# A change to a kernel

A Trainium2 kernel in raw Bass. Each change is traced through the code before it is run; then its result is given, and at the end why.

## The inputs

From the reference program:

~~~python
kernel_name = 'mk_xattn_seq_d2_seqx_r2_ca45b9'
~~~

The reference program's inputs, by name, type and shape:

~~~text
x: float32 [8, 512, 512]
ctx_1024: float32 [8, 512, 512]
L0_xattn_Wq: float32 [512, 512]
L0_xattn_Wk: float32 [512, 512]
L0_xattn_Wv: float32 [512, 512]
L1_xattn_gq: float32 [512]
L1_xattn_bq: float32 [512]
L1_xattn_gkv: float32 [512]
L1_xattn_bkv: float32 [512]
L1_xattn_Wq: float32 [512, 512]
L1_xattn_Wkv: float32 [512, 1024]
L1_xattn_Wproj: float32 [512, 512]
L1_xattn_bproj: float32 [512]
L1_xattn_gm: float32 [512]
L1_xattn_bm: float32 [512]
L1_xattn_W1: float32 [512, 2048]
L1_xattn_b1: float32 [2048]
L1_xattn_W2: float32 [2048, 512]
L1_xattn_b2: float32 [512]
~~~

## The kernel

This version passes the check below. Parts that the changes do not touch are left out, as marked.

~~~python
import numpy as np
import concourse.bass as bass
from concourse import mybir
F32 = mybir.dt.float32
F32R = mybir.dt.float32r
ACT = mybir.ActivationFunctionType
ALU = mybir.AluOpType
AX = mybir.AxisListType
P = 128
T = 512
D = 512
F = 2048
B = 8
NH = 16
DK = D // NH
FC = D // P
TC = T // P
HC = F // P
G = P // DK
# ... lines 20 to 23 left out
VW = 2 * DK + 1
CH = NH * TC
NP = B + 1
# ... lines 27 to 29 left out
NCOLS = 6 * FC + HC
# ... lines 31 to 35 left out
PRE = 6
COST = {"a": 2.0, "tg": 2.0, "ht": 2.0}
def parts_of(kind):
    return 1 if kind in COST else 4
class Plan:
    def __init__(self):
        self.ticks = 0
# ... lines 43 to 50 stand in the diff
        if u not in self.no:
            self.no[u] = len(self.units)
            self.units.append(u)
# ... lines 54 to 57 left out
    def spread(self, ticks, units, front=False, behind=False):
        todo = [(u, i, COST.get(u[0], 12.0) / parts_of(u[0])) for u in units for i in range(parts_of(u[0]))]
        places = [(t, p) for t in ticks for p in ((0,) if front else (2,) if behind else (0, 1, 2))]
        total, done, at = sum(x[2] for x in todo), 0.0, 0
        for u, i, cost in todo:
            self.unit_number(u)
# ... lines 64 to 69 stand in the diff
    def core(self, first, last, tick):
        for s in range(first, last):
            at = tick + s - first
            self.s_at[at], self.t_at[at + SHIFT], self.pv_at[at + WEIGH] = s, s, s
            self.tick_of_s[s], self.tick_of_pv[s] = at, at + WEIGH
    def build(self):
        spread = self.spread
        for t, units in enumerate(([("a", 0, c) for c in range(FC)], [("a", 1, c) for c in range(FC)],
                                   [("k", 0, 0)], [("q", 0, 0)], [("v", 0, 0), ("v", 0, 1)],
                                   [("v", 0, 2), ("v", 0, 3)])):
# ... lines 80 to 83 left out
        def keys_values(b):
            units = []
# ... lines 86 to 90 left out
        early = [("a", 2, c) for c in range(FC)]
        for b in range(6):
            early += keys_values(b)
        drained = t0 + CH + WEIGH
        spread(range(t0 + 9, drained), early)
# ... lines 96 to 108 stand in the diff
            for g in range(G):
                queries.append(("q", n, g))
# ... lines 111 to 117 stand in the diff
            return [("hid", n, 4 * group + c) for c in range(4)]
# ... lines 119 to 163 stand in the diff
NO = PLAN.no
TICKS = PLAN.ticks
def listed(pairs):
    out = {}
    for t, x in pairs:
        out.setdefault(t, []).append(x)
    return out
EVACUATED = {}
for _u in PLAN.units:
    _t, _p = PLAN.ends[_u]
    EVACUATED.setdefault((_t + (_p == 2), _p == 1), []).append(_u)
NORMS = [("y", b) for b in range(B)] + [("x", b) for b in range(B)] + [("h", n) for n in range(1, NP)]
# ... lines 176 to 184 stand in the diff
    return ("a", 2 + b if kind == "y" else 10 + b, FC - 1)
def ready(*u):
    return NO[u] + 1
def emptied(*u):
    t, p = PLAN.ends[u]
    return t + (p == 2)
def norm_ticks(kind, i):
    if kind == "y" or i and kind == "x":
        at = PLAN.end("a", (2 if kind == "y" else 10) + i, 0) - 6
        if i == 0:
            at = PRE + 1
        elif (kind, i) == ("x", 1):
# ... lines 197 to 208 stand in the diff
        a, b, c = norm_ticks(*u)
        stats += [(at, (*u, t)) for t, at in enumerate(a)]
        deviations.append((b, u))
        scales += [(at, (*u, t)) for t, at in enumerate(c)]
# ... lines 213 to 233 left out
WHOLE_LOAD = {"wk": 0, "wv": PRE + 3, "wq": PRE + 11}
WHOLE_HI = listed([(PRE + 1, "wk"), (PRE + 5, "wv"), (PRE + 14, "wq")])
WHOLE_LO = listed([(PRE + 1 + c // 2, ("wk", c)) for c in range(FC)] + [(PRE + 5 + c // 2, ("wv", c))
# ... lines 237 to 251 stand in the diff
        stored = max(PLAN.end("k", n, g), PLAN.end("q", n, g)) + 1
        heads.append((max(at - STACK_AHEAD, stored), h))
        rows.append((at + TC, h))
        at = PLAN.tick_of_pv[h * TC + TC - 1]
        places.append((at + (4 if h % G == 0 else 1), h))
    for n in range(NP):
        for g in range(G):
            at = PLAN.tick_of_pv[n * CH + g * G * TC] - 12
            values.append((max(at, max(PLAN.end("v", n, c) for c in range(TC)) + 1), (n, g)))
    for u in PLAN.units:
        if u[0] in ("k", "q", "v"):
            stores.append((PLAN.end(*u) + 1, u))
    for kind, b in STAGED[2:]:
        i = STAGE_NO[kind, b]
# ... lines 266 to 288 stand in the diff
def xattn_program(nc, x, ctx, l0wq, l0wk, l0wv, wq, wk, wv, wo, w1, w2, cols, bproj, b2, ident, out):
    def scratch(name, shape):
        return nc.dram_tensor(name, shape, F32, kind="Internal").ap()
    kd = scratch("k_scratch", (NP, D, 2, T))
    qd = scratch("q_scratch", (NP, D, 2, T))
    vd = scratch("v_scratch", (NP, G, P, TC, G * VW))
    w1d = scratch("w1_scratch", (HC, P, FC * 2 * P))
    w2d = scratch("w2_scratch", (HC, P, 2 * D))
    place = [-(-nc.sbuf_base // 64) * 64]
    def sb(name, shape, dt, at=None):
        size = 4 * int(np.prod(shape[1:]))
        if at is None:
            at = place[0]
            place[0] += -(-size // 64) * 64
        return nc.alloc_sbuf_tensor_at(name, shape, dt, offset=at)
# ... lines 304 to 316 left out
    bp_s = sb("bp_s", [P, D], F32)
    id_s = sb("id_s", [P, P], F32)
    col_s = sb("col_s", [P, NCOLS], F32)
# ... lines 320 to 330 left out
    tgt2_at = place[0]
    tgt2 = sb("tgt2", [P, TC, D], F32)
    wo_at = place[0]
    wo_s = sb("wo_s", [P, 2, FC, D], F32R)
# ... lines 335 to 340 left out
    place[0] = xres_b_at + 4 * 2 * NH * VW
    ht_at = place[0]
    ht = sb("ht", [P, TC, D], F32)
    hT_at = place[0]
    hT = sb("hT", [P, 2, FC, T], F32R)
# ... lines 346 to 356 stand in the diff
    l0wv_s = sb("l0wv_s", [P, 2, FC, D], F32R, at=oT_at)
# ... lines 358 to 369 stand in the diff
    v_out = sb("v_out", [P, 2, NH, VW], F32R, at=xres_b_at)
    xt0 = sb("xt0", [P, TC, D], F32, at=ht_at)
    wo_raw = sb("wo_raw", [P, FC, D], F32, at=ht_at)
    aT = sb("aT", [P, 2, 2, FC, T], F32R, at=g_at)
    stage = sb("stage", [P, 2, TC, D], F32, at=h_at)
# ... lines 375 to 378 left out
    ps_o = nc.alloc_psum_tensor("ps_o", [P, T], F32)
    ps_d = nc.alloc_psum_tensor("ps_d", [P, 3, T], F32)
    def bank(u):
        return ps_d[:, NO[u] % 3]
    sem = nc.alloc_semaphore
    ident_loaded = sem("ident_loaded")
    const_loaded = sem("const_loaded")
# ... lines 386 to 389 left out
    wo_loaded = sem("wo_loaded")
    piece_loaded = [sem(f"piece_loaded_{i}") for i in range(2)]
    piece_stored = [sem(f"piece_stored_{i}") for i in range(2)]
# ... lines 393 to 397 left out
    piece_split = sem("piece_split")
    wo_hi = sem("wo_hi")
    wo_split = sem("wo_split")
    unit_ready = sem("unit_ready")
    hi_ready = sem("hi_ready")
    evacuated = sem("evacuated")
# ... lines 404 to 424 left out
    o_joined = sem("o_joined")
# ... lines 426 to 431 left out
    normed = sem("normed")
    res_loaded = [sem(f"res_loaded_{i}") for i in range(2)]
# ... lines 434 to 444 stand in the diff
    def staged_src(kind, b):
        return rows(ctx if kind == "y" else x, b)
    whole_dram = {"wk": wk, "wv": wv, "wq": wq}
    whole_s = {"wk": wk_s, "wv": wv_s, "wq": wq_s}
    def piece_view(i, a):
        if i < PIECES // 2:
            return piece_out[:, i % 2].rearrange("p c (k a j) -> p c k a j", k=FC, a=2)[:, :, :, a]
# ... lines 452 to 459 stand in the diff
        return xt0 if (kind, i) == ("x", 0) else stage[:, STAGE_NO[kind, i] % 2]
    block_cm = nc.Block()
    block = block_cm.__enter__()
    @block.sync
    def _(sp):
        def load_stack(h):
# ... lines 466 to 474 left out
            for dst, src in ((q_st[0:2 * DK, k], qd[n, own]), (k_st[0:2 * DK, k], k_hi),
                             (q_st[2 * DK:KQ, k], qd[n, own, 0]), (k_st[2 * DK:KQ, k], kd[n, own, 1])):
                sp.dma_start(dst.bitcast(F32), src).then_inc(stack_loaded[k], 16)
# ... lines 478 to 482 left out
        def place_head(h):
            j, done = h % G, h // G
            q = slice(j * DK, j * DK + DK)
            sp.wait_ge(o_moved, h + 1)
            if done:
                sp.wait_ge(o_joined, done)
# ... lines 489 to 502 left out
        def store(kind, n, i):
            sp.wait_ge(evacuated, ready(kind, n, i))
# ... lines 505 to 513 left out
        def load_stage(kind, b):
            i = STAGE_NO[kind, b]
            if i >= 2:
                sp.wait_ge(unit_ready, ready(*transposed(*STAGED[i - 2])))
            sp.dma_start(stage[:, i % 2], staged_src(kind, b)).then_inc(stage_loaded[i % 2], 16)
# ... lines 519 to 523 left out
                sp.wait_ge(whole_split, i)
            sp.dma_start(whole_raw[:], whole_dram[name]).then_inc(whole_loaded, 16)
# ... lines 526 to 536 stand in the diff
            dst = w1d if i < PIECES // 2 else w2d
# ... lines 538 to 543 stand in the diff
            elif n == 1:
                for s in range(2):
                    sp.wait_ge(v_stored[s], 16 * (NP * TC // 2))
            else:
                for s in range(2):
                    sp.wait_ge(kq_stored[s], 16 * (NP * G))
            sp.dma_start(xres[n % 2][:], rows(x, n - 1)).then_inc(res_loaded[n % 2], 16)
        def store_out(n, t):
            if t < 0:
                sp.wait_ge(evacuated, ready("y2", n, 15))
                sp.dma_start(rows(out, n - 1), xres[n % 2][:]).then_inc(out_stored[n % 2], 16)
            else:
                sp.wait_ge(evacuated, ready("y2", n, 12 + t))
                sp.dma_start(rows(out, n - 1)[:, t], xres[n % 2][:, t]).then_inc(out_stored[n % 2], 16)
# ... lines 558 to 560 left out
        sp.dma_start(xt0[:], rows(x, 0)).then_inc(x0_loaded, 16)
        sp.dma_start(l0wq_raw[:], l0wq).then_inc(l0_loaded["l0wq"], 16)
        sp.dma_start(l0wv_raw[:], l0wv).then_inc(l0_loaded["l0wv"], 16)
        sp.dma_start(col_s[:], cols).then_inc(const_loaded, 16)
        sp.dma_start(bp_s[:], bproj.partition_broadcast(P)).then_inc(const_loaded, 16)
        sp.dma_start(b2_s[:], b2.partition_broadcast(P)).then_inc(const_loaded, 16)
        for tick in range(TICKS):
# ... lines 568 to 573 left out
            for h in PLACES.get(tick, []):
                place_head(h)
            for n, g in VALUES.get(tick, []):
# ... lines 577 to 582 stand in the diff
                load_stage(kind, b)
            if tick == PRE:
# ... lines 585 to 588 left out
            for i in range(PIECES):
                if tick == piece_tick(i) - 3:
                    load_piece(i)
# ... lines 592 to 598 stand in the diff
        sp.wait_ge(out_stored[(last - 1) % 2], 16 * (last // 2))
    @block.tensor
    def _(pe):
        def transposes(u, src):
            for t in range(TC):
                ins = nc.tensor.transpose(bank(u)[:, t * P:t * P + P], src(t), id_s[:])
            ins.then_inc(unit_ready, 1)
        def part(kind, n, c, i):
            u = (kind, n, c)
            if i == 0 and NO[u] >= 3:
                pe.wait_ge(evacuated, NO[u] - 2)
            if kind == "a":
                if n in (1, 10):
                    src = xt0
                else:
                    src = stage[:, (STAGE_NO["y", max(0, n - 2)] if n < 10 else STAGE_NO["x", n - 10]) % 2]
                if c == 0:
# ... lines 616 to 619 left out
                    else:
                        pe.wait_ge(normed, NORM_NO["y" if n < 10 else "x", (n - 2) % B] + 1)
                transposes(u, lambda t: src[:, t, c * P:c * P + P])
                return
            if kind == "tg":
                pe.wait_ge(o_joined, c + 1)
# ... lines 626 to 632 left out
            if kind in ("k", "q", "v"):
                act = (1 if kind == "q" else 0) if n == 0 else (9 if kind == "q" else 1) + n
                if c == 0:
                    pe.wait_ge(evacuated, ready("a", act, i))
                src = aT[:, act % 2]
# ... lines 638 to 645 left out
                if kind == "v":
                    lhs, rhs = [src[:, a, i, c * P:c * P + P] for a in range(2)], [w[:, b, i] for b in range(2)]
# ... lines 648 to 674 stand in the diff
                ins.then_inc(unit_ready, 1)
        def fill(tick, at):
            for kind, n, c, i in PLAN.fill.get((tick, at), []):
                part(kind, n, c, i)
        pe.wait_ge(ident_loaded, 16)
        for tick in range(TICKS):
# ... lines 681 to 706 left out
            if s is not None:
                h, c = divmod(s, TC)
                group = h // G
# ... lines 710 to 718 left out
                for m, src in enumerate((p_hi, p_lo)):
                    ins = nc.tensor.matmul(ps_o[0:VW], v_s[:, group % 2, c, h % G], src[:, c],
# ... lines 721 to 724 left out
    def _(act):
        def plain(u, dst, src):
            act.wait_ge(unit_ready, NO[u] + 1)
            act.activation(dst, src, ACT.Identity).then_inc(hi_ready, 1)
        def affine(u, dst, gain, bias, c):
            act.wait_ge(unit_ready, NO[u] + 1)
# ... lines 731 to 733 left out
        def evacuate(kind, n, c):
            u = (kind, n, c)
            if kind == "a":
# ... lines 737 to 739 left out
                else:
                    if n == 2 and c == 0:
                        act.wait_ge(const_loaded, 48)
# ... lines 743 to 745 left out
            elif kind in ("k", "q"):
# ... lines 747 to 749 left out
                plain(u, kq_out[:, j % 2, 0], bank(u))
            elif kind == "v":
                j = V_NO[u]
# ... lines 753 to 777 stand in the diff
                act.wait_ge(ln_shift, no + 1)
# ... lines 779 to 785 stand in the diff
            ins = act.activation(dst[:, t], src[:, t], ACT.Identity, bias=shift[:, no % 2, t:t + 1],
                                 scale=rstd[:, no % 2, t:t + 1])
            if t == TC - 1:
                ins.then_inc(normed, 1)
        def l0_weights(name, dst, raw):
            act.wait_ge(l0_loaded[name], 16)
            act.activation(dst[:, 0], raw[:], ACT.Identity).then_inc(l0_hi, 1)
        for tick in range(TICKS):
            for u in EVACUATED.get((tick, False), []):
                evacuate(*u)
# ... lines 796 to 802 stand in the diff
                act.wait_ge(t_ready, s + 1)
                if s >= TC:
# ... lines 805 to 813 left out
                act.activation(whole, ps_t[:, c % 2], ACT.Exp, scale=SCALE).then_inc(p_exp, 1)
            for u in EVACUATED.get((tick, True), []):
# ... lines 816 to 824 stand in the diff
                act.wait_ge(pv_done, s + 1)
# ... lines 826 to 835 stand in the diff
                l0_weights("l0wk", l0wk_s, l0wk_raw)
            if tick == 1:
# ... lines 838 to 840 left out
            for name in WHOLE_HI.get(tick, []):
                if name == "wq":
                    act.wait_ge(unit_ready, ready("q", 0, G - 1))
                act.wait_ge(whole_loaded, 16 * (WHOLE.index(name) + 1))
                act.activation(whole_s[name][:, 0], whole_raw[:], ACT.Identity).then_inc(whole_hi, 1)
    @block.vector
    def _(dve):
        def low(u, dst, hi, view=lambda b: b):
            dve.wait_ge(hi_ready, PLAN.hi_no[u] + 1)
            dve.tensor_tensor(dst, view(bank(u)), hi.bitcast(F32), ALU.subtract).then_inc(evacuated, 1)
        def evacuate(kind, n, c):
# ... lines 852 to 861 left out
                low(u, v_out[:, j, :, 1:2 * DK:2], v_out[:, j, :, 0:2 * DK:2],
                    lambda b: b.rearrange("p (h d) -> p h d", h=NH))
# ... lines 864 to 870 stand in the diff
            elif kind == "out":
                if c == 0:
                    dve.wait_ge(res_summed, n)
                dve.wait_ge(unit_ready, NO[u] + 1)
# ... lines 875 to 884 stand in the diff
                    dve.wait_ge(b2_summed, n)
                dve.wait_ge(unit_ready, NO[u] + 1)
                t = c % TC
                dve.tensor_tensor(xres[n % 2][:, t], bank(u), xres[n % 2][:, t], ALU.add).then_inc(evacuated, 1)
        def statistics(kind, i, t):
            src, no = source(kind, i), NORM_NO[kind, i]
            if kind == "h":
                dve.wait_ge(evacuated, ready("out", i, t))
            elif t == 0:
# ... lines 894 to 897 left out
                else:
                    dve.wait_ge(evacuated, ready("tg", 0, G - 1))
# ... lines 900 to 902 left out
            dve.drain()
            if no >= 2:
                dve.wait_ge(ln_shift, no - 1)
            for r in range(TC):
                ins = dve.bn_aggr(mv[:, no % 2, r], stats[:, r])
            ins.then_inc(ln_var, 1)
        def invert(n, g, step):
            done = n * G + g
            if step == 0:
                for j in range(G):
                    dve.wait_ge(o_placed[j], (done + 1) * (16 * PLACE_DMAS))
# ... lines 914 to 934 left out
        for tick in range(TICKS):
# ... lines 936 to 949 left out
            if s is not None and s % TC != POOL_CHUNK:
                c = s % TC
                dve.wait_ge(p_exp, s + 1)
                dve.tensor_tensor(p_lo[:, c], ps_t[:, c % 2], p_hi[:, c].bitcast(F32),
                                  ALU.subtract).then_inc(p_split, 1)
# ... lines 955 to 967 left out
    def _(pool):
        def whole_low(name, c):
# ... lines 970 to 972 left out
            ins = pool.tensor_tensor(w[:, 1, c], whole_raw[:, c], w[:, 0, c].bitcast(F32), ALU.subtract)
            if c == FC - 1:
                ins.then_inc(whole_split, 1)
        def piece(i):
            if i == 0:
                pool.wait_ge(unit_ready, ready("k", 0, G - 1))
            if i >= 2:
                pool.wait_ge(piece_stored[i % 2], 16 * (i // 2))
            pool.wait_ge(piece_loaded[i % 2], 16 * (i // 2 + 1))
            pool.tensor_copy(piece_view(i, 0), piece_in(i)).then_inc(piece_hi, 1)
# ... lines 983 to 995 stand in the diff
            if no >= 2:
                pool.wait_ge(normed, no - 1)
            if no:
                pool.wait_ge(ln_shift, no)
            pool.tensor_tensor(var_e[:], mv[:, no % 2, :, 1], eps_s[:], ALU.add).then_inc(ln_eps, 1)
            pool.tensor_scalar(m_mean[:], mv[:, no % 2, :, 0], -1.0, None, ALU.mult).then_inc(ln_minus, 1)
            pool.wait_ge(ln_eps, no + 1)
            pool.tensor_tensor(rstd[:, no % 2], var_e[:], m_half[:], ALU.pow).then_inc(ln_rstd, 1)
            pool.wait_ge(ln_minus, no + 1)
            pool.wait_ge(ln_rstd, no + 1)
            pool.tensor_tensor(shift[:, no % 2], m_mean[:], rstd[:, no % 2], ALU.mult).then_inc(ln_shift, 1)
        def join(n, g, step):
            done = n * G + g
            if step == 0:
                for j in range(G):
                    pool.wait_ge(o_placed[j], (done + 1) * (16 * PLACE_DMAS))
                pool.tensor_tensor(o_a, o_a, o_b, ALU.add).then_inc(join_own, 1)
            elif step == 1:
                pool.wait_ge(join_own, done * 3 + 1)
                pool.wait_ge(inv_ready, done + 1)
                if n == 0:
                    if g == 0:
                        pool.wait_ge(unit_ready, ready("v", 0, TC - 1))
                    pool.tensor_tensor(o_l0[:, g], o_a, rs[:], ALU.mult).then_inc(o_joined, 1)
                    pool.sem_inc(join_own, 2)
                    return
                if g == 0:
                    pool.wait_ge(unit_ready, ready("tg", 0, G - 1) if n == 1 else ready("out", n - 1, TC - 1))
# ... lines 1024 to 1026 left out
            elif step == 3 and n:
                pool.wait_ge(join_own, done * 3 + 3)
                pool.tensor_tensor(oT[:, 1, g], o_a, oT[:, 0, g].bitcast(F32), ALU.subtract).then_inc(o_joined, 1)
# ... lines 1030 to 1032 left out
        for tick in range(TICKS):
            s = PLAN.t_at.get(tick)
            if s is not None and s % TC == POOL_CHUNK:
# ... lines 1036 to 1038 left out
                pool.tensor_tensor(p_lo[:, POOL_CHUNK], p_full[:], p_hi[:, POOL_CHUNK].bitcast(F32),
                                   ALU.subtract).then_inc(p_pool_split, 1)
            for n, g, step in JOINS.get(tick, []):
                join(n, g, step)
            for kind, i in DEVIATIONS.get(tick, []):
                inverse_deviation(kind, i)
# ... lines 1045 to 1054 stand in the diff
                piece(i)
            for b, t in X_SUMS.get(tick, []):
                i = STAGE_NO["x", b]
                buf = stage[:, i % 2]
                if t == 0:
                    pool.wait_ge(stage_loaded[i % 2], 16 * (i // 2 + 1))
                    if b == 1:
                        pool.wait_ge(evacuated, ready("tg", 0, G - 1))
                ins = pool.tensor_tensor(buf[:, t], buf[:, t], tgt2[:, t], ALU.add)
                if t == TC - 1:
                    ins.then_inc(x_summed, 1)
            if tick == BIAS_AT:
                pool.wait_ge(const_loaded, 48)
                pool.tensor_tensor(tgt2[:], tgt2[:], bp_s[:].unsqueeze(1).broadcast_to([P, TC, D]), ALU.add)\
                    .then_inc(bias_added, 1)
            for n, t in RES_SUMS.get(tick, []):
                if t == 0:
                    pool.wait_ge(res_loaded[n % 2], 16 * ((n + 1) // 2))
                    pool.wait_ge(bias_added, 1)
                ins = pool.tensor_tensor(xres[n % 2][:, t], xres[n % 2][:, t], tgt2[:, t], ALU.add)
                if t == TC - 1:
                    ins.then_inc(res_summed, 1)
            for n in B2_SUMS.get(tick, []):
# ... lines 1078 to 1085 stand in the diff
           L1_xattn_bm, L1_xattn_W1, L1_xattn_b1, L1_xattn_W2, L1_xattn_b2):
    import concourse.bacc as bacc
    from concourse.bass_utils import run_bass_kernel_spmd
# ... lines 1089 to 1094 left out
    w1 = np.asarray(L1_xattn_W1).reshape(FC, P, HC, P).transpose(2, 1, 0, 3).reshape(HC, P, FC * P)
# ... lines 1096 to 1121 left out
~~~

## The check

Each version is built for the chip and then run in the instruction-level simulator with its race detector on. The run must end, and the outputs must be finite and agree with the reference within bounds. A version can fail by a data race, a semaphore race, a deadlock, NaN or inf, wrong values, a read of memory that it has not written, or a refusal by the build. The simulator fills memory that was never written with NaN and refuses most reads of bytes that still belong to an earlier tile.

## Change 1, to the kernel above

~~~diff
--- before.py
+++ after.py
@@ -43,8 +43,8 @@
         self.s_at, self.t_at, self.pv_at = {}, {}, {}
         self.fill = {}
         self.tick_of_s, self.tick_of_pv = {}, {}
-        self.bursts = {}
-        self.units, self.no, self.ends, self.hi_no = [], {}, {}, {}
+        self.bursts, self.by_chunk = {}, {}
+        self.units, self.no, self.starts, self.ends, self.hi_no = [], {}, {}, {}, {}
         self.his = 0
         self.build()
     def unit_number(self, u):
@@ -64,6 +64,8 @@
             at = min(len(places) - 1, int((done + cost / 2) * len(places) / total))
             t, p = places[at]
             self.fill.setdefault((t, p), []).append((*u, i))
+            if i == 0:
+                self.starts[u] = t
             done += cost
             if i == parts_of(u[0]) - 1:
                 self.ends[u] = (t, p)
@@ -96,13 +98,13 @@
         late = keys_values(6) + keys_values(7)
         gap = drained
         first = [("a", 10, c) for c in range(FC)]
-        for i, units in enumerate(([("tg", 0, g) for g in range(G - 1)] + late[:8], [("tg", 0, G - 1)],
-                                   late[8:11], late[11:14],
+        for i, units in enumerate(([("tg", 0, g) for g in range(G - 1)] + late[:2], late[2:6], [("tg", 0, G - 1)],
+                                   late[6:11], late[11:14],
                                    [u for pair in zip(first, late[14:18]) for u in pair], [("q", 1, 0)],
                                    late[18:] + [("q", 1, 1), ("q", 1, 2)])):
             spread([gap + i], units, front=True)
         self.gap = gap
-        self.base = {n: gap + 7 + (n - 1) * CH for n in range(1, NP + 1)}
+        self.base = {n: gap + 8 + (n - 1) * CH for n in range(1, NP + 1)}
         self.core(CH, NP * CH, self.base[1])
         queries = [("q", 1, 3)] + [("a", 11, c) for c in range(FC)]
         for n in range(2, NP):
@@ -111,7 +113,7 @@
                 if n + 1 < NP:
                     queries.append(("a", 10 + n, g))
         base = self.base
-        spread(range(base[1], base[2] + 14), queries[:-2])
+        spread(range(base[1], base[2] + 15), queries[:-6])
         def second(n, group):
             return [("y2", n, 4 * group + t) for t in range(TC)]
         def hidden(n, group):
@@ -119,45 +121,57 @@
         def burst(tick, n, group, units):
             self.bursts.setdefault(tick, []).append((n, group))
             spread([tick], units, front=True)
+        def by_chunk(tick, n, group):
+            self.by_chunk.setdefault(tick, []).append((n, group))
         for n in range(2, NP + 1):
             at, old, new = base[n], n - 2, n - 1
             tail = n == NP
             outs = [("out", new, t) for t in range(TC)]
             turns = [("ht", new, c) for c in range(FC)]
             if tail:
+                spread([at + 5], second(old, 1)[:2], front=True)
+                spread([at + 6], second(old, 1)[2:], front=True)
+                burst(at + 7, old, 2, hidden(old, 3))
                 drain = at + WEIGH
-                burst(at + 5, old, 2, second(old, 1))
-                spread([at + 6], hidden(old, 3), behind=True)
-                burst(drain, old, 3, second(old, 2))
-                spread([drain + 1], outs, front=True)
-                spread([drain + 2], second(old, 3), front=True)
-                spread([drain + 3], turns, front=True)
-                spread([drain + 4], hidden(new, 0), front=True)
-                burst(drain + 5, new, 0, hidden(new, 1))
-                burst(drain + 6, new, 1, second(new, 0))
-                spread([drain + 7], hidden(new, 2), front=True)
-                burst(drain + 8, new, 2, second(new, 1))
-                spread([drain + 9], hidden(new, 3), front=True)
-                burst(drain + 10, new, 3, second(new, 2))
-                spread([drain + 11], second(new, 3), front=True)
-                self.ticks = drain + 13
+                spread([drain - 1], second(old, 2)[:2], behind=True)
+                by_chunk(drain - 1, old, 3)
+                spread([drain + 1], second(old, 2)[2:], front=True)
+                spread([drain + 2], second(old, 3)[:1], front=True)
+                spread([drain + 3], outs, front=True)
+                spread([drain + 4], second(old, 3)[1:3], front=True)
+                spread([drain + 5], turns[:2] + second(old, 3)[3:] + turns[2:], front=True)
+                spread([drain + 6], hidden(new, 0), front=True)
+                by_chunk(drain + 6, new, 0)
+                spread([drain + 7], hidden(new, 1), front=True)
+                by_chunk(drain + 7, new, 1)
+                spread([drain + 8], second(new, 0), front=True)
+                spread([drain + 9], hidden(new, 2), front=True)
+                by_chunk(drain + 9, new, 2)
+                spread([drain + 10], second(new, 1), front=True)
+                spread([drain + 11], hidden(new, 3), front=True)
+                by_chunk(drain + 11, new, 3)
+                spread([drain + 12], second(new, 2), front=True)
+                spread([drain + 13], second(new, 3), front=True)
+                self.ticks = drain + 15
                 continue
             if old:
                 burst(at + 5, old, 2, second(old, 1)[:2])
-                spread(range(at + 6, at + 14), second(old, 1)[2:] + hidden(old, 3)[:2])
-                spread(range(at + 14, at + 23), outs + hidden(old, 3)[2:])
-                burst(at + 23, old, 3, second(old, 2)[:2])
+                spread(range(at + 6, at + 15), second(old, 1)[2:] + hidden(old, 3)[:3])
+                spread(range(at + 15, at + 22), outs)
+                spread(range(at + 22, at + 24), hidden(old, 3)[3:])
+                burst(at + 24, old, 3, second(old, 2)[:2])
                 rest = second(old, 2)[2:]
-                spread(range(at + 24, at + 42), turns[:1] + rest[:1] + turns[1:2] + rest[1:] + turns[2:] + hidden(new, 0))
-                burst(at + 42, new, 0, second(old, 3)[:2])
-                spread(range(at + 43, at + 56), second(old, 3)[2:] + hidden(new, 1))
-            else:
-                spread(range(at + 14, at + 23), outs[:1] + queries[-2:-1] + outs[1:3] + queries[-1:] + outs[3:])
-                spread(range(at + 25, at + 42), turns + hidden(new, 0))
-                burst(at + 42, new, 0, [])
-                spread(range(at + 43, at + 56), hidden(new, 1))
-            burst(at + 56, new, 1, second(new, 0)[:2])
-            spread(range(at + 57, at + CH + 5), second(new, 0)[2:] + hidden(new, 2))
+                spread(range(at + 25, at + 40), rest[:1] + turns[:2] + rest[1:] + turns[2:] + hidden(new, 0))
+                burst(at + 40, new, 0, second(old, 3)[:2])
+                spread(range(at + 41, at + 55), second(old, 3)[2:] + hidden(new, 1))
+            else:
+                spread(range(at + 15, at + 22), outs)
+                spread(range(at + 22, at + 35), queries[-6:])
+                spread(range(at + 35, at + 44), turns + hidden(new, 0))
+                burst(at + 44, new, 0, [])
+                spread(range(at + 45, at + 55), hidden(new, 1))
+            burst(at + 55, new, 1, second(new, 0)[:2])
+            spread(range(at + 56, at + CH + 5), second(new, 0)[2:] + hidden(new, 2))
     def end(self, *u):
         return self.ends[u][0]
 PLAN = Plan()
@@ -176,9 +190,10 @@
 NORM_NO = {u: i for i, u in enumerate(NORMS)}
 KQ_NO = {u: i for i, u in enumerate(u for u in PLAN.units if u[0] in ("k", "q"))}
 V_NO = {u: i for i, u in enumerate(u for u in PLAN.units if u[0] == "v")}
-GELU_NO = {u: i for i, u in enumerate(u for t in sorted(PLAN.bursts) for u in PLAN.bursts[t])}
+GELUS = sorted([*PLAN.bursts.items(), *PLAN.by_chunk.items()])
+GELU_NO = {u: i for i, u in enumerate(u for t, us in GELUS for u in us)}
 G_HALVES = listed([(t + (1 + c if t < PLAN.base[NP] else 0), (n, group, c))
-                   for t in sorted(PLAN.bursts) for n, group in PLAN.bursts[t] for c in range(4)])
+                   for t, us in GELUS for n, group in us for c in range(4)])
 STAGED = [("y", b) for b in range(B)] + [("x", b) for b in range(1, B)]
 STAGE_NO = {u: i for i, u in enumerate(STAGED)}
 def transposed(kind, b):
@@ -197,12 +212,10 @@
             at = PLAN.gap + 3
         return (at, at, at + 1, at + 1), at + 2, (at + 3, at + 3, at + 4, at + 4)
     if kind == "x":
-        at = PLAN.gap + 1
+        at = PLAN.gap + 2
         return (at,) * 4, at, (at + 1,) * 4
-    at = [emptied("out", i, t) for t in range(TC)]
-    if i < NP - 1:
-        at = [t + 1 for t in at]
-    return tuple(at), at[-1], (at[-1],) * 4
+    at = tuple(emptied("out", i, t) for t in range(TC))
+    return at, at[-1], (at[-1] + 1,) * 4
 def norm_tables():
     stats, deviations, scales = [], [], []
     for u in NORMS:
@@ -237,15 +250,15 @@
                   for c in range(FC)] + [(PRE + 14 + c // 2, ("wq", c)) for c in range(FC)])
 PIECES = 16
 def piece_tick(i):
-    return PRE + 19 + (i * 5) // 2
+    return PRE + 19 + 5 * i if i < PIECES // 2 else PLAN.base[1] + 4 + 5 * (i - PIECES // 2)
 PIECE_SPLIT = listed([(piece_tick(i), i) for i in range(PIECES)])
-X_SUMS = listed([(norm_ticks("x", b)[0][0] - (4 if b > 2 else 3) + t if b > 1 else PLAN.gap + 2, (b, t)) for b in range(1, B) for t in range(TC)])
-RES_SUMS = listed([(PLAN.base[n + 1] + (10 if n == 1 else 3) + t, (n, t)) for n in range(1, NP) for t in range(TC)])
-BIAS_AT = PLAN.base[2] + 8
-WO_AT = PLAN.base[1] + 30
+X_SUMS = listed([(norm_ticks("x", b)[0][0] - (4 if b > 2 else 3) + t if b > 1 else PLAN.gap + 3, (b, t)) for b in range(1, B) for t in range(TC)])
+RES_SUMS = listed([(PLAN.base[n + 1] + 3 + t, (n, t)) for n in range(1, NP) for t in range(TC)])
+BIAS_AT = PLAN.base[2] - 3
+WO_AT = PLAN.base[1] + 48
 B2_SUMS = listed([(norm_ticks("h", n)[2][0] + 1, n) for n in range(1, NP)])
 def sync_tables():
-    heads, rows, places, values, stores, stage, first, second, res, outs = ([] for _ in range(10))
+    heads, rows, places, values, stores, stage, res, outs = ([] for _ in range(8))
     for h in range(NP * NH):
         at = PLAN.tick_of_s[h * TC]
         n, g = h // NH, h % NH // G
@@ -266,23 +279,39 @@
         freed = PLAN.end(*transposed(*STAGED[i - 2])) + 1
         stage.append((max(freed, norm_ticks(kind, b)[0][0] - (4 if kind == "y" else 9)), (kind, b)))
     for n in range(1, NP):
-        for c in range(HC):
-            before = n * HC + c - 4 - HC
-            freed = PLAN.end("hid", before // HC + 1, before % HC) + 1 if before >= 0 else PLAN.base[1] + 56
-            first.append((max(freed, PLAN.base[n + 1] - 8), (n, c)))
-        for group in range(4):
-            before = n * 4 + group - 1 - 4
-            at = PLAN.base[2] + 30
-            if before >= 0:
-                at = PLAN.end("y2", before // 4 + 1, before % 4 * 4 + 3) + 1
-            second += [(at + (2 * c if at < PLAN.base[NP] else 0), (n, group, c)) for c in range(4)]
-        res.append((PLAN.base[n + 1], n))
+        res.append((PLAN.base[n + 1] - (40 if n == 1 else 0), n))
         if n < NP - 1:
             outs.append((PLAN.end("y2", n, 15) + 1, (n, -1)))
         else:
             outs += [(PLAN.end("y2", n, 12 + t) + 1, (n, t)) for t in range(TC)]
-    return [listed(x) for x in (heads, rows, places, values, stores, stage, first, second, res, outs)]
-HEADS, ROWS, PLACES, VALUES, STORES, STAGE_LOADS, W1_LOADS, W2_LOADS, RES_LOADS, OUT_STORES = sync_tables()
+    return [listed(x) for x in (heads, rows, places, values, stores, stage, res, outs)]
+HEADS, ROWS, PLACES, VALUES, STORES, STAGE_LOADS, RES_LOADS, OUT_STORES = sync_tables()
+W1_RING, W2_RING = 4, 6
+W1_PIECES = [(n, c) for n in range(1, NP) for c in range(HC)]
+def freed_by(kind, j):
+    if kind == "w1":
+        return ("hid", *W1_PIECES[j - W1_RING]) if j >= W1_RING else None
+    if j < W2_RING:
+        return None
+    n, c = W1_PIECES[j - W2_RING]
+    return ("y2", n, c // 4 * 4 + TC - 1)
+def weight_tables():
+    early, late = [], []
+    for j, (n, c) in enumerate(W1_PIECES):
+        for kind in ("w1", "w2"):
+            u = freed_by(kind, j)
+            freed = PLAN.end(*u) + 1 if u else 0
+            if kind == "w1":
+                at = PLAN.starts["hid", n, c] - 6
+            else:
+                at = PLAN.starts["y2", n, c // 4 * 4] - 12 + 2 * (c % 4)
+            at = max(freed, at)
+            if at < PLAN.base[NP]:
+                early.append((at, (kind, j)))
+            else:
+                late.append((NO[u], PLAN.end(*u), (kind, j)))
+    return listed(early), listed([(at, x) for _, at, x in sorted(late)])
+W_LOADS, LATE_W_LOADS = weight_tables()
 def by_vector(j):
     h, c = divmod(j, TC)
     return (TC - 1) * h + (c if c >= POOL_CHUNK else c + 1)
@@ -346,11 +375,11 @@
     g_at = place[0]
     g_s = sb("g_s", [P, 2, 2, 4, T], F32R)
     h_at = place[0]
-    h_st = sb("h_st", [P, 2, 4, T], F32)
+    h_st = sb("h_st", [P, 4, T], F32)
+    w2_at = place[0]
+    w2_r = sb("w2_r", [P, W2_RING, 2, D], F32R)
     w1_at = place[0]
-    w1_r = sb("w1_r", [P, 4, FC, 2, P], F32R)
-    w2_at = place[0]
-    w2_r = sb("w2_r", [P, 4, 2, D], F32R)
+    w1_r = sb("w1_r", [P, W1_RING, FC, 2, P], F32R)
     assert place[0] <= nc.sbuf_usable_end, (place[0], nc.sbuf_usable_end)
     xres = [xres_a, xres_b]
     l0wk_s = sb("l0wk_s", [P, 2, FC, D], F32R, at=wo_at)
@@ -358,12 +387,13 @@
     l0wq_s = sb("l0wq_s", [P, 2, FC, D], F32R, at=hT_at)
     wq_s = sb("wq_s", [P, 2, FC, D], F32R, at=hT_at)
     wk_s = sb("wk_s", [P, 2, FC, D], F32R, at=w1_at)
-    wv_s = sb("wv_s", [P, 2, FC, D], F32R, at=w2_at)
+    wv_s = sb("wv_s", [P, 2, FC, D], F32R, at=h_at + 4 * 2 * TC * D)
     l0wk_raw = sb("l0wk_raw", [P, FC, D], F32, at=tgt2_at)
     l0wq_raw = sb("l0wq_raw", [P, FC, D], F32, at=p_at)
     l0wv_raw = sb("l0wv_raw", [P, FC, D], F32, at=p_at + 4 * TC * T)
     whole_raw = sb("whole_raw", [P, FC, D], F32, at=tgt2_at)
-    piece_raw = sb("piece_raw", [P, 2, 2, D], F32, at=tgt2_at)
+    w1_raw = sb("w1_raw", [P, 2, 2, D], F32, at=tgt2_at)
+    w2_raw = sb("w2_raw", [P, 2, 2, D], F32, at=ht_at)
     piece_out = sb("piece_out", [P, 2, 2, 2 * D], F32R, at=wo_at)
     o_l0 = sb("o_l0", [P, G, T], F32, at=oT_at)
     kq_out = sb("kq_out", [P, 2, 2, T], F32R, at=xres_at)
@@ -434,11 +464,11 @@
     bias_added = sem("bias_added")
     res_summed = sem("res_summed")
     b2_summed = sem("b2_summed")
-    w1_loaded = [sem(f"w1_loaded_{i}") for i in range(4)]
-    w2_loaded = [sem(f"w2_loaded_{i}") for i in range(4)]
+    w1_loaded = [sem(f"w1_loaded_{i}") for i in range(W1_RING)]
+    w2_loaded = [sem(f"w2_loaded_{i}") for i in range(W2_RING)]
     gelu_done = sem("gelu_done")
     g_hi = sem("g_hi")
-    g_split = sem("g_split")
+    g_lo = sem("g_lo")
     out_stored = [sem(f"out_stored_{i}") for i in range(2)]
     def rows(dram, b):
         return dram[b].rearrange("(c p) d -> p c d", p=P)
@@ -452,8 +482,8 @@
         return piece_out[:, i % 2].rearrange("p c (a j) -> p c a j", a=2)[:, :, a]
     def piece_in(i):
         if i < PIECES // 2:
-            return piece_raw[:, i % 2].rearrange("p c (k j) -> p c k j", k=FC)
-        return piece_raw[:, i % 2]
+            return w1_raw[:, i % 2].rearrange("p c (k j) -> p c k j", k=FC)
+        return w2_raw[:, i % 2]
     def source(kind, i):
         if kind == "h":
             return xres[i % 2]
@@ -526,11 +556,13 @@
         def load_piece(i):
             if i < 2:
                 sp.wait_ge(whole_split, len(WHOLE))
+            elif i in (PIECES // 2, PIECES // 2 + 1):
+                sp.wait_ge(unit_ready, ready("a", 10, FC - 1))
             else:
                 sp.wait_ge(piece_split, i - 1)
             src = w1 if i < PIECES // 2 else w2
             c = 2 * (i % (PIECES // 2))
-            sp.dma_start(piece_raw[:, i % 2], src[c:c + 2].rearrange("c p e -> p c e"))\
+            sp.dma_start((w1_raw if i < PIECES // 2 else w2_raw)[:, i % 2], src[c:c + 2].rearrange("c p e -> p c e"))\
                 .then_inc(piece_loaded[i % 2], 16)
         def store_piece(i):
             sp.wait_ge(piece_split, i + 1)
@@ -538,6 +570,15 @@
             c = 2 * (i % (PIECES // 2))
             sp.dma_start(dst[c:c + 2].rearrange("c p e -> p c e"), piece_out[:, i % 2].bitcast(F32))\
                 .then_inc(piece_stored[i % 2], 16)
+        def load_weight(kind, j):
+            sp.wait_ge(unit_ready, ready(*freed_by(kind, j)))
+            c = j % HC
+            if kind == "w1":
+                sp.dma_start(w1_r[:, j % W1_RING].rearrange("p k a j -> p (k a j)").bitcast(F32), w1d[c])\
+                    .then_inc(w1_loaded[j % W1_RING], 16)
+            else:
+                sp.dma_start(w2_r[:, j % W2_RING].rearrange("p a j -> p (a j)").bitcast(F32), w2d[c])\
+                    .then_inc(w2_loaded[j % W2_RING], 16)
         def load_residual(n):
             if n >= 3:
                 sp.wait_ge(out_stored[n % 2], 16 * ((n - 1) // 2))
@@ -577,6 +618,8 @@
                 load_values(n, g)
             for n in RES_LOADS.get(tick, []):
                 load_residual(n)
+            for kind, j in LATE_W_LOADS.get(tick, []):
+                load_weight(kind, j)
             for n, t in OUT_STORES.get(tick, []):
                 store_out(n, t)
             for kind, b in STAGE_LOADS.get(tick, []):
@@ -592,7 +635,7 @@
                 if tick == piece_tick(i) + 2:
                     store_piece(i)
             if tick == WO_AT - 4:
-                sp.wait_ge(unit_ready, ready("a", 10, FC - 1))
+                sp.wait_ge(piece_split, PIECES)
                 sp.dma_start(wo_raw[:], wo).then_inc(wo_loaded, 16)
         last = NP - 1
         sp.wait_ge(out_stored[last % 2], 16 * (last // 2 - 1 + TC))
@@ -648,27 +691,27 @@
                 else:
                     lhs, rhs = [w[:, a, i, c * P:c * P + P] for a in range(2)], [src[:, b, i] for b in range(2)]
             elif kind == "out":
-                if c == 0 and i == 0:
-                    pe.wait_ge(o_joined, (n + 1) * G)
+                if c == 0:
+                    pe.wait_ge(o_joined, n * G + i + 1)
                     if n == 1:
-                        pe.wait_ge(wo_split, 1)
+                        pe.wait_ge(wo_split, i + 1)
                 lhs, rhs = [oT[:, a, i, c * P:c * P + P] for a in range(2)], [wo_s[:, b, i] for b in range(2)]
             elif kind == "hid":
                 j = (n - 1) * HC + c
                 if i == 0:
-                    pe.wait_ge(w1_loaded[j % 4], 16 * (j // 4 + 1))
+                    pe.wait_ge(w1_loaded[j % W1_RING], 16 * (j // W1_RING + 1))
                 if c == 0:
                     pe.wait_ge(evacuated, ready("ht", n, i))
-                lhs, rhs = [w1_r[:, j % 4, i, a] for a in range(2)], [hT[:, b, i] for b in range(2)]
+                lhs, rhs = [w1_r[:, j % W1_RING, i, a] for a in range(2)], [hT[:, b, i] for b in range(2)]
             else:
                 group, t = divmod(c, TC)
                 done = GELU_NO[n, group]
+                j = (n - 1) * HC + 4 * group + i
                 if t == 0:
-                    if i == 0:
-                        pe.wait_ge(g_split, done + 1)
-                    pe.wait_ge(w2_loaded[i], 16 * ((n - 1) * 4 + group + 1))
+                    pe.wait_ge(g_lo, 4 * done + i + 1)
+                    pe.wait_ge(w2_loaded[j % W2_RING], 16 * (j // W2_RING + 1))
                 lhs = [g_s[:, done % 2, a, i, t * P:t * P + P] for a in range(2)]
-                rhs = [w2_r[:, i, b] for b in range(2)]
+                rhs = [w2_r[:, j % W2_RING, b] for b in range(2)]
             for m, (a, b) in enumerate(((0, 0), (0, 1), (1, 0))):
                 ins = nc.tensor.matmul(bank(u), lhs[a], rhs[b], start=(i == 0 and m == 0), stop=(i == 3 and m == 2))
             if i == 3:
@@ -753,25 +796,23 @@
                 if j >= 2:
                     act.wait_ge(v_stored[j % 2], 16 * (j // 2))
                 plain(u, v_out[:, j % 2, :, 0:2 * DK:2], bank(u).rearrange("p (h d) -> p h d", h=NH))
-        def load_w1(n, c):
-            i = (n - 1) * HC + c
-            if i >= 4:
-                act.wait_ge(unit_ready, ready("hid", (i - 4) // HC + 1, (i - 4) % HC))
-            elif i == 0:
+        def load_weight(kind, j):
+            u = freed_by(kind, j)
+            if u:
+                act.wait_ge(unit_ready, ready(*u))
+            elif kind == "w1" and j == 0:
                 act.wait_ge(unit_ready, ready("k", NP - 1, G - 1))
-                for s in range(2):
-                    act.wait_ge(piece_stored[s], 16 * (PIECES // 2))
-            act.dma_start(w1_r[:, i % 4].rearrange("p k a j -> p (k a j)").bitcast(F32), w1d[c])\
-                .then_inc(w1_loaded[i % 4], 16)
-        def load_w2(n, group, c):
-            i = (n - 1) * 4 + group
-            if c == 0:
-                if i:
-                    act.wait_ge(unit_ready, ready("y2", (i - 1) // 4 + 1, (i - 1) % 4 * 4 + 3))
-                else:
-                    act.wait_ge(unit_ready, ready("v", NP - 1, TC - 1))
-            act.dma_start(w2_r[:, c].rearrange("p a j -> p (a j)").bitcast(F32), w2d[group * 4 + c])\
-                .then_inc(w2_loaded[c], 16)
+                for r in range(2):
+                    act.wait_ge(piece_stored[r], 16 * (PIECES // 2))
+            elif kind == "w2" and j == 0:
+                act.wait_ge(unit_ready, ready("a", 9 + B, FC - 1))
+            c = j % HC
+            if kind == "w1":
+                act.dma_start(w1_r[:, j % W1_RING].rearrange("p k a j -> p (k a j)").bitcast(F32), w1d[c])\
+                    .then_inc(w1_loaded[j % W1_RING], 16)
+            else:
+                act.dma_start(w2_r[:, j % W2_RING].rearrange("p a j -> p (a j)").bitcast(F32), w2d[c])\
+                    .then_inc(w2_loaded[j % W2_RING], 16)
         def scaled(kind, i, t):
             no = NORM_NO[kind, i]
             if t == 0:
@@ -779,7 +820,7 @@
                 if (kind, i) == ("y", 0):
                     act.wait_ge(unit_ready, ready("a", 0, FC - 1))
                 elif kind == "h" and i == 1:
-                    act.wait_ge(wo_split, 1)
+                    act.wait_ge(wo_split, FC)
                 elif kind == "h":
                     act.wait_ge(unit_ready, ready("ht", i - 1, FC - 1))
             src, dst = (xres[i % 2], ht) if kind == "h" else (source(kind, i),) * 2
@@ -796,7 +837,7 @@
             for n, group in PLAN.bursts.get(tick, []):
                 done = GELU_NO[n, group]
                 act.wait_ge(evacuated, ready("hid", n, 4 * group + 3))
-                act.activation(h_st[:, done % 2], h_st[:, done % 2], ACT.Gelu).then_inc(gelu_done, 1)
+                act.activation(h_st[:], h_st[:], ACT.Gelu).then_inc(gelu_done, 4)
             s = PLAN.t_at.get(tick)
             if s is not None:
                 c = s % TC
@@ -816,9 +857,11 @@
                 evacuate(*u)
             for n, group, c in G_HALVES.get(tick, []):
                 done = GELU_NO[n, group]
-                if c == 0:
-                    act.wait_ge(gelu_done, done + 1)
-                act.activation(g_s[:, done % 2, 0, c], h_st[:, done % 2, c], ACT.Identity).then_inc(g_hi, 1)
+                if (n, group) in PLAN.by_chunk.get(tick, []):
+                    act.wait_ge(evacuated, ready("hid", n, 4 * group + c))
+                    act.activation(h_st[:, c], h_st[:, c], ACT.Gelu).then_inc(gelu_done, 1)
+                act.wait_ge(gelu_done, 4 * done + c + 1)
+                act.activation(g_s[:, done % 2, 0, c], h_st[:, c], ACT.Identity).then_inc(g_hi, 1)
             s = PLAN.pv_at.get(tick)
             if s is not None and s % TC == TC - 1:
                 h = s // TC
@@ -826,10 +869,8 @@
                 if h >= 2:
                     act.wait_ge(o_placed[(h - 2) % G], ((h - 2) // G + 1) * (16 * PLACE_DMAS))
                 act.activation(o_raw[0:VW, h % 2], ps_o[0:VW], ACT.Identity).then_inc(o_moved, 1)
-            for n, c in W1_LOADS.get(tick, []):
-                load_w1(n, c)
-            for n, group, c in W2_LOADS.get(tick, []):
-                load_w2(n, group, c)
+            for kind, j in W_LOADS.get(tick, []):
+                load_weight(kind, j)
             for kind, i, t in SCALES.get(tick, []):
                 scaled(kind, i, t)
             if tick == 0:
@@ -864,7 +905,7 @@
             elif kind == "tg":
                 dve.wait_ge(unit_ready, NO[u] + 1)
                 if c == 0:
-                    dve.wait_ge(piece_split, PIECES)
+                    dve.wait_ge(piece_split, PIECES // 2)
                 added, own = bank(u).rearrange("p (t d) -> p t d", t=TC), slice(c * P, c * P + P)
                 dve.tensor_copy(tgt2[:, :, own], added)
                 dve.tensor_tensor(xt0[:, :, own], xt0[:, :, own], added, ALU.add).then_inc(evacuated, 1)
@@ -875,10 +916,10 @@
                 dve.tensor_tensor(xres[n % 2][:, c], bank(u), xres[n % 2][:, c], ALU.add).then_inc(evacuated, 1)
             elif kind == "hid":
                 done = GELU_NO[n, c // 4]
-                if c % 4 == 0 and done >= 2:
-                    dve.wait_ge(g_split, done - 1)
+                if done:
+                    dve.wait_ge(g_lo, 4 * done - 3 + c % 4)
                 dve.wait_ge(unit_ready, NO[u] + 1)
-                dve.tensor_scalar(h_st[:, done % 2, c % 4], bank(u), col_s[:, 6 * FC + c:6 * FC + c + 1], None,
+                dve.tensor_scalar(h_st[:, c % 4], bank(u), col_s[:, 6 * FC + c:6 * FC + c + 1], None,
                                   ALU.add).then_inc(evacuated, 1)
             else:
                 if c < TC:
@@ -983,13 +1024,15 @@
             pool.wait_ge(piece_hi, i + 1)
             pool.tensor_tensor(piece_view(i, 1), piece_in(i), piece_view(i, 0).bitcast(F32), ALU.subtract)\
                 .then_inc(piece_split, 1)
-        def split_wo():
-            pool.wait_ge(wo_loaded, 16)
-            for s in range(2):
-                pool.wait_ge(piece_stored[s], 16 * (PIECES // 2))
-            pool.tensor_copy(wo_s[:, 0], wo_raw[:]).then_inc(wo_hi, 1)
-            pool.wait_ge(wo_hi, 1)
-            pool.tensor_tensor(wo_s[:, 1], wo_raw[:], wo_s[:, 0].bitcast(F32), ALU.subtract).then_inc(wo_split, 1)
+        def split_wo(c):
+            if c == 0:
+                pool.wait_ge(wo_loaded, 16)
+                for r in range(2):
+                    pool.wait_ge(piece_stored[r], 16 * (PIECES // 2))
+            pool.tensor_copy(wo_s[:, 0, c], wo_raw[:, c]).then_inc(wo_hi, 1)
+            pool.wait_ge(wo_hi, c + 1)
+            pool.tensor_tensor(wo_s[:, 1, c], wo_raw[:, c], wo_s[:, 0, c].bitcast(F32), ALU.subtract)\
+                .then_inc(wo_split, 1)
         def inverse_deviation(kind, i):
             no = NORM_NO[kind, i]
             pool.wait_ge(ln_var, no + 1)
@@ -1045,10 +1088,8 @@
             for n, group, c in G_HALVES.get(tick, []):
                 done = GELU_NO[n, group]
                 pool.wait_ge(g_hi, 4 * done + c + 1)
-                ins = pool.tensor_tensor(g_s[:, done % 2, 1, c], h_st[:, done % 2, c],
-                                         g_s[:, done % 2, 0, c].bitcast(F32), ALU.subtract)
-                if c == 3:
-                    ins.then_inc(g_split, 1)
+                pool.tensor_tensor(g_s[:, done % 2, 1, c], h_st[:, c], g_s[:, done % 2, 0, c].bitcast(F32),
+                                   ALU.subtract).then_inc(g_lo, 1)
             for name, c in WHOLE_LO.get(tick, []):
                 whole_low(name, c)
             for i in PIECE_SPLIT.get(tick, []):
@@ -1078,8 +1119,9 @@
                 pool.wait_ge(normed, NORM_NO["h", n] + 1)
                 pool.tensor_tensor(xres[n % 2][:], xres[n % 2][:], b2_s[:].unsqueeze(1).broadcast_to([P, TC, D]),
                                    ALU.add).then_inc(b2_summed, 1)
-            if tick == WO_AT:
-                split_wo()
+            for c in range(FC):
+                if tick == WO_AT + 2 * c:
+                    split_wo(c)
     block_cm.__exit__(None, None, None)
 def kernel(x, ctx_1024, L0_xattn_Wq, L0_xattn_Wk, L0_xattn_Wv, L1_xattn_gq, L1_xattn_bq, L1_xattn_gkv,
            L1_xattn_bkv, L1_xattn_Wq, L1_xattn_Wkv, L1_xattn_Wproj, L1_xattn_bproj, L1_xattn_gm,
~~~

### Trace

1. The hunks, in order.
 - Plan: adds `by_chunk` and `starts`, moves `base` to `gap + 8`, and changes the spreads of `late`, `queries`, outs, hid and y2.
 - `GELUS`/`GELU_NO`: merge bursts and by-chunk groups.
 - `norm_ticks`: x0 and h move.
 - Tables: pieces, X_SUMS, RES_SUMS, `BIAS_AT`, `WO_AT`, weight loads.
 - SBUF: one `h_st`, six `w2_r` slots, moved `wv_s`, `w1_raw` at `tgt2_at` and `w2_raw` at `ht_at`.
 - Semaphores: `g_lo` replaces `g_split`; `gelu_done` counts by four.
 - SP: piece waits, late weights, and the `wo` wait. PE: per-chunk waits for out and y2, and `W1_RING` for the constant 4 in hid.
 - ACT, DVE and Pool: weight loads, Gelu by chunk, the `tg` wait, and `split_wo(c)`.

2. Space. The old tail was h_st 16 KiB + w1_r 16 + w2_r 16 = 48 KiB. The new one is 8 + 24 + 16 = 48 KiB. `wv_s` at h_at+16 KiB ends at h_at+32 KiB, where `w1_at` and `wk_s` begin. The total is unchanged.

3. Does a w2 load hit live `stage` or `wv_s`? Slots 0 and 1 lie on `stage[1]`, slots 2 to 5 on `wv_s`. Load j=0 waits `ready("a", 9 + B, FC - 1)`, the transposes of a17. The last v units belong to `late`, numbered earlier than a17, so `unit_ready` covers both readers. Loads 1 to 5 follow on the ACT queue.

4. Ring reuse. w2 j=6 waits on y2(1,3), the last reader of j=0. j=10 waits on y2(1,7), the last reader of j=4. w1 j=4 waits on hid(1,0). PE expects `16 * (j // W2_RING + 1)`, so j=6 needs 32 on slot 0. Late SP loads use the same `freed_by` wait, so increments on one slot stay ordered across the two issuing queues.

5. Single `h_st`. DVE for group number `done` waits `4 * done - 3 + c % 4`. For done=1, c=0 that is 1, the low half of chunk 0. Pool made it after `g_hi`, so Gelu, copy and subtract of the old chunk are finished. A burst adds 4 to `gelu_done` and four single Gelus also add 4, so `4 * done + c + 1` agrees. The g_s slot is two groups old; PE program order and the earlier y2 units precede the next hid evacuations in the printed spreads.

6. Pieces. Piece 8 loads into `w2_raw` after a(10,3), the last transpose from `xt0`. SP passed `store_piece(7)`, with its wait for `piece_split` 8, earlier in program order, so `piece_loaded[0]` is not incremented under an open wait. DVE's `tg` waits `PIECES // 2`, enough for `w1_raw` on `tgt2`. `wo_raw` follows `piece_split` 16 on the same bytes. These close.

7. h statistics now run at `emptied("out", i, t)`. With 21 places and 48 cost units, out 0 ends at `int(10.5 * 21 / 48)` = 4, position 1 of tick at+16. Would DVE wait for its own later evacuation? The order of DVE's middle evacuations and statistics is in left-out lines, so this stays undecided.

8. Who else touches `tgt2`? X_SUMS reads it as x + tgt2, and the bias is added in place at `BIAS_AT = PLAN.base[2] - 3`, which is base[1]+61 because CH = 16·4 = 64. The bias used to come at base[2]+8. Does every X_SUM still precede it?

9. Locate a(17,0). `queries` starts with q(1,3) and four a11: 12 + 8 = 20. n=2..6 give 5·(48 + 8) = 280, so 300. q(7,0) makes 312. The dropped last six are q(7,3), a(17,3) and q(8,0..3), leaving after a(17,0) the units q(7,1), a(17,1), q(7,2), a(17,2) = 28. The total is 312 + 2 + 28 = 342. The range has 64 + 15 = 79 ticks, 237 places. The place is int(313·237/342) = 216, tick base[1]+72.

10. `norm_ticks("x", 7)` subtracts 6: base[1]+66. X_SUMS subtracts 4 and adds t: base[1]+62, 63, 64, 65. The bias is at base[1]+61. All four sums of batch 7 now come after it. For b=6, a(16,0) has 256 before it, place int(257·237/342) = 178, tick 59, sums at 49 to 52, still before the bias. In the old code a(17,0) sat at int(313·234/380) = 192, tick 64, sums from 54, with the bias at 72.

11. Is the new read ordered behind the write? The writer is `pool.tensor_tensor(tgt2[:], tgt2[:], bp_s...).then_inc(bias_added, 1)`. The reader is `pool.tensor_tensor(buf[:, t], buf[:, t], tgt2[:, t], ALU.add)`, and its only printed wait at b=7 is `stage_loaded`, a DMA completion that does not depend on the bias. RES_SUMS, the intended later reader, does carry `pool.wait_ge(bias_added, 1)`, and `wo_hi` and `piece_hi` guard other Pool write-then-read pairs in the same way. The Trainium skill's GPSIMD reference says that completion gates only what waits on the instruction's semaphore and does not hold back the next Pool instruction. It names stale reads for partitions of a different core; here the partitions match, but no semaphore edge exists either. A join between ticks 61 and 62 might lend an edge through `join_own`; JOINS is left out.

12. If the order holds anyway, batch 7 gets x + tgt2 + bproj before its query normalisation, where the other batches get x + tgt2. Queries of batch 7 are then finite but wrong wherever bproj is not zero.

13. Weighing. Rings, aliases and Gelu counts close. The fault is the bias moving ahead of batch 7's sums. The first symptom to expect is the race detector reporting the unguarded read of `tgt2` after the bias write on Pool; wrong values would follow if something unseen orders the pair.

Verdict before the run: it fails with a data race (chance of passing: 9 in 100).

### Result

The version failed with a data race.

~~~text
RaceCondition: Single-core race (core 0)
READ(tgt2_74) without proper synchronization with prior op WRITE(tgt2_74) which is Pool instruction #192, but this READ is only synchronized with Pool instructions through #189.
Prior Instruction I-22681 :  PL TensorTensor wait:S[const_loaded]>=48 out=[dt.float32@tgt2_74_set:[[2048, 128], [1, 2048]]] in=[dt.float32@tgt2_74_set:[[2048, 128], [1, 2048]], dt.float32@bp_s_60_set:[[512, 128], [0, 4], [1, 512]]] op=AluOpType.add  update:S[bias_added]++1
Current Instruction I-22684 :  PL TensorTensor wait:S[stage_loaded_0]>=128 out=[dt.float32@stage_104_set:[[4096, 128], [1, 512]]] in=[dt.float32@stage_104_set:[[4096, 128], [1, 512]], dt.float32@tgt2_74_set:[[2048, 128], [1, 512]]] op=AluOpType.add 
~~~

## Trying a fix

Steps 10 and 11 found it: WRITE #192 is the `BIAS_AT` addition. I-22684 is batch 7's chunk 0 sum, buffer 0, `stage_loaded_0` at 128. The bias must follow those sums, hence base[2]+2, and an `x_summed` wait makes that order explicit.

~~~diff
--- before.py
+++ after.py
@@ -255,5 +255,5 @@
 X_SUMS = listed([(norm_ticks("x", b)[0][0] - (4 if b > 2 else 3) + t if b > 1 else PLAN.gap + 3, (b, t)) for b in range(1, B) for t in range(TC)])
 RES_SUMS = listed([(PLAN.base[n + 1] + 3 + t, (n, t)) for n in range(1, NP) for t in range(TC)])
-BIAS_AT = PLAN.base[2] - 3
+BIAS_AT = PLAN.base[2] + 2
 WO_AT = PLAN.base[1] + 48
 B2_SUMS = listed([(norm_ticks("h", n)[2][0] + 1, n) for n in range(1, NP)])
@@ -1107,4 +1107,5 @@
             if tick == BIAS_AT:
                 pool.wait_ge(const_loaded, 48)
+                pool.wait_ge(x_summed, B - 1)
                 pool.tensor_tensor(tgt2[:], tgt2[:], bp_s[:].unsqueeze(1).broadcast_to([P, TC, D]), ALU.add)\
                     .then_inc(bias_added, 1)
~~~

Batch 7's sums end at base[2]+1 and the bias comes at base[2]+2, before `RES_SUMS` at base[2]+3, which waits for `bias_added`. Seven batches increment `x_summed`, all earlier on Pool, so waiting for B - 1 = 7 neither deadlocks nor leaves an increment uncounted. Space does not change. The remaining risk is a second fault hidden by the first, chiefly the order of h statistics and evacuations in left-out DVE lines. Chance of passing: 83 in 100.

The patched version passed the check.

The pass confirms the cause: with the bias at base[2]+2, batch 7's sums read `tgt2` before it changes, though this was not run on a chip. It cures the fault and gives up five of the eleven ticks by which the change moved the bias forward, from base[2]+8 to base[2]-3. Pool's program order already issues the sums first; the added `x_summed` wait synchronizes the bias write with their reads. The forecast's doubt about h statistics rested on left-out DVE lines.

## Why change 1 failed

The rule comes from the message: a Pool read must be synchronized with the earlier Pool write of the same bytes, and here no wait on `bias_added` stands between them. Before the change the schedule left room: batch 7's sums ran at base[1]+54 to 57 and the bias at base[1]+72, so each sum read `tgt2` before the write.

On a chip, both operands start at partition 0, so each Q7 core meets its own partitions; the GPSIMD page names stale reads only across cores. The order alone may therefore be harmless, but issued in this order batch 7 would normalize x + tgt2 + bproj, which is wrong wherever bproj is not zero (not run).

The trace in hindsight. Steps 8 to 11 decided it, and their recount holds: place 216 of 237 gives tick 72 for a(17,0). The message settles step 11's doubt: whatever edge `join_own` in the left-out JOINS might lend, synchronization does not reach the bias write. Step 7 rested on left-out DVE lines; the patched version keeps the printed h timing and passes, so no fault shows there in the simulator. Step 12's wrong values were not run; in the patched version the sums of batch 7 come before the bias.

To carry over. When a retiming moves an in-place update of a shared buffer, recompute the tick of the last reader that needs the old value, and check what orders each reader against the update.
